# A change to a kernel

A Trainium2 kernel in Tile for eight cores. Each change is traced through the code before it is run; then its result is given, and at the end why.

## The inputs

From the reference program:

~~~python
kernel_name = 'mk_vit_tower_d1_tok_img1024_r4_4554fd'
~~~

The reference program's inputs, by name, type and shape, before any split over the cores:

~~~text
x: bfloat16 [16, 5, 128, 128]
L0_tok_W: bfloat16 [320, 256]
L0_tok_gamma: bfloat16 [256]
L0_attn_Wq: bfloat16 [256, 1024]
L0_attn_Wk: bfloat16 [256, 1024]
L0_attn_Wv: bfloat16 [256, 1024]
L0_attn_Wg: bfloat16 [256, 1024]
L0_attn_Wa: bfloat16 [256, 16]
L0_attn_ba: bfloat16 [16]
L0_attn_Wo: bfloat16 [1024, 256]
L0_attn_gn_w: bfloat16 [1024]
L0_attn_gn_b: bfloat16 [1024]
L0_ffn_w_router: bfloat16 [256, 8]
L0_ffn_w1: bfloat16 [8, 256, 1024]
L0_ffn_b1: bfloat16 [8, 1024]
L0_ffn_w2: bfloat16 [8, 1024, 256]
L0_ffn_b2: bfloat16 [8, 256]
~~~

## The kernel

This version passes the check below.

~~~python
import contextlib
import ml_dtypes
import numpy as np
from concourse import bass, mybir
from concourse.libnrt import PhysicalAddress, get_dma_mask_from_physical, logical_to_physical_core_id
AF = mybir.ActivationFunctionType
ALU = mybir.AluOpType
BF = mybir.dt.bfloat16
F32 = mybir.dt.float32
ALL = (mybir.EngineType.PE, mybir.EngineType.Activation, mybir.EngineType.DVE, mybir.EngineType.Pool, mybir.EngineType.SP)
C = 96
def input_shard_spec():
    return {"x": (("core_a", "core_b", "hbm"), None, None, None)}
def kernel(tc, ins, outs):
    nc = tc.nc
    full = lambda a: a[tuple(slice(None) for _ in a.shape)]
    ins = {k: full(a) for k, a in ins.items()}
    out = full(outs[0])
    x = ins["x"]
    ii = np.arange(128)
    ident_np = np.eye(128, dtype=np.float32)
    bones_np = np.kron(np.eye(2, dtype=np.float32), np.full((64, 64), 1.0 / 128, np.float32))
    icol_np = (1 + ii[:, None]).astype(np.float32)
    mask_np = np.where(ii[:, None] > ii[None, :], np.float32(-1e30), np.float32(0.0))
    tri_np = (ii[:, None] <= ii[None, :]).astype(np.float32)
    iota_np = np.broadcast_to(1 + ii[None, :], (128, 128)).astype(np.float32)
    cf_d = nc.inline_tensor(np.concatenate([ident_np, bones_np, icol_np, np.tile(np.kron(np.eye(8), np.ones((8, 1))), (2, 1))], axis=1).astype(np.float32), name="cst_f")
    cb_d = nc.inline_tensor(
        np.concatenate([ident_np, mask_np, mask_np, tri_np, iota_np, np.ones((128, 128), np.float32), np.roll(ident_np, 64, axis=1)], axis=1).astype(ml_dtypes.bfloat16),
        name="cst_b",
    )
    with (
        tc.manual_schedule(engines={mybir.EngineType.PE, mybir.EngineType.Activation, mybir.EngineType.DVE, mybir.EngineType.Pool, mybir.EngineType.SP}),
        tc.sbuf_pool(name="const", bufs=1) as cp,
        tc.sbuf_pool(name="wts", bufs=1) as wp,
        tc.sbuf_pool(name="act", bufs=1) as ap,
        tc.sbuf_pool(name="work", bufs=3) as wk,
        tc.tile_pool(name="dram", bufs=2, space=bass.MemoryType.DRAM) as dp,
        tc.psum_pool(name="psA", bufs=3) as psA,
        tc.psum_pool(name="psC", bufs=1) as psC,
        contextlib.ExitStack() as late,
    ):
        psB_cm = tc.psum_pool(name="psB", bufs=2)
        psB = psB_cm.__enter__()
        pd = {}
        def switch_psum():
            psB_cm.__exit__(None, None, None)
            pd["D"] = late.enter_context(tc.psum_pool(name="psD", bufs=2, reuse_waits="tile"))
        xt = ap.tile([80, 2, 2048], BF, name="xt", tag="th")
        wt = wp.tile([80, 4, 256], BF, name="wt")
        cb = cp.tile([128, 896], BF, name="cb")
        cf = cp.tile([128, 265], F32, name="cf")
        gam = cp.tile([128, 256], BF, name="gam")
        warm = cp.tile([128, 512], BF, name="warm")
        nc.vector.memset(warm[:], 0.0)
        engs = [nc.sync, nc.scalar]
        wsrc = ins["L0_tok_W"].rearrange("(ci j) d -> ci j d", j=8)
        def load_x(b, c, g, eng):
            src = x[b, c].rearrange("(hp i) w -> i hp w", i=8)
            dst = xt[g * 40 + c * 8 : g * 40 + c * 8 + 8, b].rearrange("p (hp w) -> p hp w", w=128)
            eng.dma_start(out=dst[:, :, 0 : 128 - g], in_=src[:, :, g:128])
        nc.gpsimd.dma_start(out=gam[:], in_=ins["L0_tok_gamma"].unsqueeze(0).to_broadcast([128, 256]))
        for g in range(2):
            nc.gpsimd.dma_start(out=wt[g * 40 : g * 40 + 40], in_=wsrc[:, g::2, :])
        for b in range(2):
            for c in range(5):
                for g in range(2):
                    load_x(b, c, g, nc.gpsimd if b == 1 and c == 4 else (nc.sync, nc.scalar)[g])
        nc.scalar.dma_start(out=cb[:], in_=cb_d[:, :])
        wa = wp.tile([128, 2, 32], BF, name="wa")
        nc.vector.memset(wa[:], 0.0)
        wa_n = wp.tile([128, 2, 16], BF, name="wa_n")
        ba_p = cp.tile([1, 32], BF, name="ba_p")
        nc.vector.memset(ba_p[:], 0.0)
        ba_n = cp.tile([1, 16], BF, name="ba_n")
        nc.gpsimd.dma_start(out=wa_n[:], in_=ins["L0_attn_Wa"].rearrange("(k p) n -> p k n", p=128))
        nc.gpsimd.dma_start(out=ba_n[:], in_=ins["L0_attn_ba"].unsqueeze(0))
        for par in range(2):
            nc.gpsimd.tensor_copy(wa[:, :, 8 * par : 8 * par + 8], wa_n[:, :, par::2])
            nc.gpsimd.tensor_copy(ba_p[:, 8 * par : 8 * par + 8], ba_n[:, par::2])
        nc.gpsimd.dma_start(out=cf[:], in_=cf_d[:, :])
        vec = cp.tile([80, 128], BF, name="vec")
        nc.gpsimd.dma_start(out=vec[0:64, :], in_=ins["L0_ffn_b1"].rearrange("e (m p) -> (e m) p", p=128))
        nc.gpsimd.dma_start(out=vec[64:72, :], in_=ins["L0_attn_gn_w"].rearrange("(m p) -> m p", p=128))
        nc.gpsimd.dma_start(out=vec[72:80, :], in_=ins["L0_attn_gn_b"].rearrange("(m p) -> m p", p=128))
        wr_b = cp.tile([128, 2, 8], BF, name="wr_b")
        nc.gpsimd.dma_start(out=wr_b[:], in_=ins["L0_ffn_w_router"].rearrange("(k p) n -> p k n", p=128))
        b2_b = cp.tile([8, 256], BF, name="b2_b")
        nc.gpsimd.dma_start(out=b2_b[:], in_=ins["L0_ffn_b2"][:, :])
        wq = {}
        for nm in ("Wq", "Wk", "Wv", "Wg"):
            wq[nm] = wp.tile([128, 2, 1024], BF, name="w_" + nm)
            nc.sync.dma_start(out=wq[nm][:], in_=ins["L0_attn_" + nm].rearrange("(k p) n -> p k n", p=128))
        wo = wp.tile([128, 8, 256], BF, name="wo")
        w1 = wp.tile([128, 8, 2, 1024], BF, name="w1")
        w2 = wp.tile([128, 8, 8, 256], BF, name="w2")
        def load_late():
            nc.sync.dma_start(out=wo[:], in_=ins["L0_attn_Wo"].rearrange("(m p) n -> p m n", p=128))
            for e in range(8):
                nc.sync.dma_start(out=w1[:, e], in_=ins["L0_ffn_w1"][e].rearrange("(k p) n -> p k n", p=128))
                nc.sync.dma_start(out=w2[:, e], in_=ins["L0_ffn_w2"][e].rearrange("(m p) n -> p m n", p=128))
        identf, bones, icol, hmask = cf[:, 0:128], cf[:, 128:256], cf[:, 256:257], cf[:, 257:265]
        identb, maskb, tri = cb[:, 0:128], cb[:, 128:384].rearrange("p (a c) -> p a c", a=2), cb[:, 384:512]
        iota, onesb, rollb = cb[:, 512 : 512 + C], cb[:, 640:768], cb[:, 768:896]
        nhalf = cp.tile([128, 8], F32, name="nhalf")
        nc.gpsimd.memset(nhalf[:], -0.5)
        LR = ap.tile([128, 2, 2, 256], BF, name="LR")
        pc6 = ap.tile([64, 8, 2, 256], BF, name="pc6", tag="D1")
        nc.vector.memset(pc6[:, 0:6], 1.0)
        nc.vector.memset(pc6[:, 6:8], 0.0)
        for a_ in range(2):
            nc.vector.memset(pc6[:, 6 + a_, 0, 128 * a_ + 64 : 128 * a_ + 128], -1e30)
            nc.vector.memset(pc6[:, 6 + a_, 1, 128 * a_ : 128 * a_ + 64], 1.0)
        ones = cp.tile([64, 256], F32, name="ones")
        nc.vector.memset(ones[:], 1.0)
        gnw = cp.tile([128, 2, 8], F32, name="gnw")
        b1f = cp.tile([128, 8, 8], F32, name="b1f")
        wrf = cp.tile([128, 2, 8], F32, name="wrf")
        def prep_vec():
            vps = psA.tile([128, 80], BF, name="vps", tag="ps")
            nc.tensor.transpose(vps[:], vec[:], identb[0:80, 0:80])
            nc.vector.tensor_copy(b1f[:].rearrange("p e m -> p (e m)"), vps[:, 0:64])
            nc.vector.tensor_scalar_mul(gnw[:].rearrange("p a m -> p (a m)"), vps[:, 64:80], 0.5)
        h = ap.tile([128, 4, 256], F32, name="h")
        xnT = ap.tile([128, 2, 512], BF, name="xnT")
        qk = ap.tile([128, 8, 2, 512], BF, name="qk")
        v = ap.tile([128, 4, 1024], BF, name="v")
        th = ap.tile([128, 8, 512], BF, name="th")
        oT = ap.tile([128, 8, 512], BF, name="oT", tag="oT")
        D = {0: ap.tile([128, 16, 384], BF, name="D0", tag="D0")}
        def rstd(dst, var):
            nc.gpsimd.tensor_tensor(dst, var, nhalf[:, 0:1], ALU.pow)
        def center_router():
            cps = psA.tile([128, 8], F32, name="cps", tag="ps")
            for k in range(2):
                nc.tensor.matmul(cps[:], onesb, wr_b[:, k, :], start=(k == 0), stop=(k == 1))
            for k in range(2):
                nc.vector.scalar_tensor_tensor(wrf[:, k, :], cps[:], -1.0 / 256, wr_b[:, k, :], ALU.mult, ALU.add)
        def act_table(fn):
            d_ = wk.tile([128, 1], F32, name="dummy", bufs=1)
            nc.scalar.activation(d_[:], warm[:, 0:1], fn)
        def warm_pe(n, late=False):
            wps = psC.tile([128, 512], F32, name="wmp", tag="acc")
            for _ in range(n):
                nc.tensor.matmul(wps[:], warm[:, 0:128], warm[:], start=True, stop=True)
        emb = {}
        def embed_mm(b):
            e2_ps = psB.tile([128, 2, 512], F32, name="e_ps", tag="psb")
            for i in range(2):
                for s in range(4):
                    nc.tensor.matmul(e2_ps[:, i, 0:256], xt[:, b, i * 1024 + 2 * s : i * 1024 + 2 * s + 1017 : 8], wt[:, s, :], start=(s == 0), stop=(s == 3))
            emb[b] = e2_ps
        def embed_st(b):
            st = wk.tile([128, 2, 6], F32, name="st", bufs=2)
            for i in range(2):
                nc.vector.bn_stats(st[:, i], emb[b][:, i, 0:256])
            emb[b] = emb[b], st
        def embed_front(b):
            e2_ps, st = emb[b]
            mv = wk.tile([128, 2, 2], F32, name="mv", bufs=2)
            ve = wk.tile([128, 2], F32, name="ve", bufs=2)
            us = []
            for i in range(2):
                nc.vector.bn_aggr(mv[:, i], st[:, i])
            for i in range(2):
                u = wk.tile([128, 256], F32, name="u", tag="u", bufs=4)
                us.append(u)
                nc.vector.scalar_tensor_tensor(u[:], e2_ps[:, i, 0:256], mv[:, i, 0:1], gam[:], ALU.subtract, ALU.mult)
            nc.vector.tensor_scalar_add(ve[:], mv[:, :, 1], 1e-5)
            st2 = wk.tile([128, 2, 6], F32, name="st2", bufs=2)
            mv2 = wk.tile([128, 2, 2], F32, name="mv2", bufs=2)
            w_ = wk.tile([128, 2], F32, name="w_", bufs=2)
            for i in range(2):
                nc.vector.bn_stats(st2[:, i], us[i][:])
            for i in range(2):
                nc.vector.bn_aggr(mv2[:, i], st2[:, i])
            nc.vector.scalar_tensor_tensor(w_[:], ve[:], 1e-5, mv2[:, :, 1], ALU.mult, ALU.add)
            r1 = wk.tile([128, 2], F32, name="r1", bufs=2)
            s2 = wk.tile([128, 2], F32, name="s2", bufs=2)
            nc.gpsimd.tensor_tensor(s2[:], w_[:], nhalf[:, 0:2], ALU.pow)
            nc.gpsimd.tensor_tensor(r1[:], ve[:], nhalf[:, 0:2], ALU.pow)
            emb[b] = us, mv2, s2, r1
        def embed_back(b):
            us, mv2, s2, r1 = emb[b]
            xns = []
            for i in range(2):
                xn = wk.tile([128, 256], BF, name="xn")
                xns.append(xn)
                nc.vector.tensor_scalar(xn[:], us[i][:], mv2[:, i, 0:1], s2[:, i : i + 1], ALU.subtract, ALU.mult)
            x_ps = psA.tile([128, 2, 2, 128], BF, name="x_ps", tag="ps")
            for i in range(2):
                for k in range(2):
                    nc.tensor.transpose(x_ps[:, k, i, :], xns[i][:, k * 128 : k * 128 + 128], identb)
            (nc.scalar.copy if b == 0 else nc.vector.tensor_copy)(xnT[:, :, b * 256 : b * 256 + 256], x_ps[:].rearrange("p k i c -> p k (i c)"))
            for i in range(2):
                nc.gpsimd.tensor_scalar_mul(h[:, 2 * b + i, :], us[i][:], r1[:, i : i + 1])
        scr = dp.tile([2, 16, 8, 2, 256], BF, name="scr")
        def decay_prep(b):
            q = slice(32 * b, 32 * b + 32)
            a_ps = psA.tile([64, 256], F32, name="a_ps", tag="ps")
            for k in range(2):
                nc.tensor.matmul(a_ps[q], wa[:, k, :], xnT[:, k, b * 256 : b * 256 + 256], start=(k == 0), stop=False)
            nc.tensor.matmul(a_ps[q], ba_p[:], cb[0:1, 640:768].unsqueeze(1).to_broadcast([1, 2, 128]), start=False, stop=True)
            sp = wk.tile([64, 256], F32, name="sp", bufs=1)
            nc.scalar.activation(sp[q], a_ps[q], AF.Softplus)
            return sp
        def decay_chain(b, sp):
            q = slice(32 * b, 32 * b + 32)
            cum = wk.tile([64, 256], F32, name="cum", bufs=1)
            nc.vector.tensor_tensor_scan(cum[q], ones[q], sp[q], 0.0, ALU.mult, ALU.add)
            res = wk.tile([64, 256], F32, name="res", tag="sp", bufs=1)
            eng = nc.vector if b == 0 else nc.gpsimd
            eng.tensor_copy(pc6[q, 0, 0], cum[q])
            eng.tensor_tensor(res[q], cum[q], pc6[q, 0, 0], ALU.subtract)
            eng.tensor_copy(pc6[q, 1, 0], res[q])
            eng.tensor_tensor(res[q], res[q], pc6[q, 1, 0], ALU.subtract)
            eng.tensor_copy(pc6[q, 2, 0], res[q])
            if b == 0:
                decay_fin(b)
        def decay_fin(b):
            q = slice(32 * b, 32 * b + 32)
            nc.vector.tensor_scalar_mul(pc6[q, 3:6, 1], pc6[q, 0:3, 0], -1.0)
            nc.sync.dma_start(out=scr[b], in_=pc6[32 * b : 32 * b + 16])
            nc.sync.dma_start(out=LR[:, b].rearrange("p l x -> p (l x)"), in_=scr[b].rearrange("h k l x -> (h k) (l x)"))
        Lh = {}
        def l_build(b, i, eng):
            Lh[b, i] = wk.tile([128, 256], BF, name="Lh", bufs=8)
            eng.tensor_scalar_mul(Lh[b, i][:], LR[:, b, 0, :], hmask[:, i : i + 1])
        def qk_mm(b, mp):
            bs = slice(b * 256, b * 256 + 256)
            p = psB.tile([128, 2, 512], F32, name="qk_ps", tag="psb")
            for j in range(2):
                m = 2 * mp + j
                for i, nm in enumerate(("Wq", "Wk")):
                    for k in range(2):
                        nc.tensor.matmul(p[:, j, i * 256 : i * 256 + 256], wq[nm][:, k, m * 128 : m * 128 + 128], xnT[:, k, bs], start=(k == 0), stop=(k == 1))
            nc.scalar.activation(qk[:, 2 * mp : 2 * mp + 2, :, bs], p[:].rearrange("p j (i x) -> p j i x", i=2), AF.Silu)
        def qk1_mm(m, tag="ps"):
            p = (psA if tag == "ps" else pd["D"]).tile([128, 512], F32, name="qk1_ps", tag=tag)
            for i, nm in enumerate(("Wq", "Wk")):
                for k in range(2):
                    nc.tensor.matmul(p[:, i * 256 : i * 256 + 256], wq[nm][:, k, m * 128 : m * 128 + 128], xnT[:, k, 256:512], start=(k == 0), stop=(k == 1))
            tq = wk.tile([128, 512], F32, name="tq", bufs=2)
            nc.scalar.activation(tq[:], p[:], AF.Tanh, scale=0.5)
            qk1[m] = p, tq
        qk1 = {}
        def qk1_st(m):
            p, tq = qk1[m]
            nc.vector.scalar_tensor_tensor(qk[:, m, :, 256:512], tq[:].rearrange("p (i x) -> p i x", i=2), 1.0, p[:].rearrange("p (i x) -> p i x", i=2), ALU.add, ALU.mult)
        def v_mm(t, hf, eng=None, tag="ps"):
            p = (psA if tag == "ps" else pd["D"]).tile([128, 512], F32, name="v_ps", tag=tag)
            for k in range(2):
                nc.tensor.matmul(p[:], xnT[:, k, t * 128 : t * 128 + 128], wq["Wv"][:, k, hf * 512 : hf * 512 + 512], start=(k == 0), stop=(k == 1))
            (nc.scalar.copy if eng else nc.vector.tensor_copy)(v[:, t, hf * 512 : hf * 512 + 512], p[:])
        def g_mm(b, m, tag="ps"):
            bs = slice(b * 256, b * 256 + 256)
            p = (psA if tag == "ps" else pd["D"]).tile([128, 512], F32, name="g_ps", tag=tag)
            for k in range(2):
                nc.tensor.matmul(p[:, 0:256], wq["Wg"][:, k, m * 128 : m * 128 + 128], xnT[:, k, bs], start=(k == 0), stop=(k == 1))
            nc.scalar.activation(th[:, m, bs], p[:, 0:256], AF.Tanh, scale=0.5)
        def d_pair(b, i):
            if b not in D:
                D[b] = ap.tile([128, 16, 384], BF, name="D1", tag="D1")
            dps = [psA.tile([128, 512], F32, name="dps", tag="ps") for _ in range(2)]
            for g in range(2):
                for j in range(2):
                    q = slice(64 * j, 64 * j + 64)
                    dg = dps[j][:].rearrange("p (a c) -> p a c", c=256)[:, :, 64 * (j ^ g) : 64 * (j ^ g) + 64]
                    nc.tensor.matmul(dg, (rollb if g else identb)[q, :], maskb[q, :, q], start=(g == 0), stop=False, skip_group_check=True)
            Lt, Rt = Lh[b, i], LR[:, b, 1]
            for a in range(2):
                for j in range(2):
                    q = slice(64 * j, 64 * j + 64)
                    nc.tensor.matmul(dps[j][:, 256 * a : 256 * a + 256 - 128 * a], Lt[q, 128 * a : 128 * a + 128], Rt[q, 128 * a : 256], start=False, stop=a == 1, skip_group_check=True)
            for j in range(2):
                nc.scalar.activation(D[b][:, 2 * i + j, :], dps[j][:, 0:384], AF.Exp)
        ost = {}
        As, Sp = {}, {}
        def att_s0(b, m):
            bs = slice(b * 256, b * 256 + 256)
            if m == 0:
                ost[b] = wk.tile([128, 8, 6], F32, name="ost", bufs=2)
            if b == 0:
                sps2 = psB.tile([128, 2, 512], F32, name="sps", tag="psb")
                sps = [sps2[:, 0], sps2[:, 1], sps2]
            else:
                sps = [pd["D"].tile([128, 512], F32, name="sps1", tag="pse") for _ in range(2)]
            for hh in range(2):
                ps_ = slice(64 * hh, 64 * hh + 64)
                q_ = qk[ps_, m, 0, bs]
                k_ = qk[ps_, m, 1, bs]
                nc.tensor.matmul(sps[hh][:, 0:256], k_[:, 0:128], q_, start=True, stop=True)
                nc.tensor.matmul(sps[hh][:, 256:384], k_[:, 128:256], q_[:, 128:256], start=True, stop=True)
            As[b, m] = sps
        def att_s(b, m):
            att_s0(b, m)
            att_a(b, m)
        def att_a(b, m, hs=(0, 1)):
            if 0 in hs:
                Sp[b, m] = As[b, m]
                As[b, m] = wk.tile([128, 2, 384], BF, name="A", bufs=4)
            sps, A = Sp[b, m], As[b, m]
            if b == 0:
                nc.vector.tensor_tensor(A[:], sps[2][:, :, 0:384], D[b][:, 2 * m : 2 * m + 2, :], ALU.mult)
            else:
                for hh in hs:
                    nc.vector.tensor_tensor(A[:, hh], sps[hh][:, 0:384], D[b][:, 2 * m + hh, :], ALU.mult)
        def att_o(b, m, st=True):
            bs = slice(b * 256, b * 256 + 256)
            A = As[b, m]
            ops = (psC if b == 0 else psA).tile([128, 512], F32, name="ops", tag="acc" if b == 0 else "ps")
            for hh in range(2):
                hd = 2 * m + hh
                po = slice(64 * hh, 64 * hh + 64)
                nc.tensor.matmul(ops[po, 0:256], v[:, 2 * b, hd * 64 : hd * 64 + 64], A[:, hh, 0:256], start=True, stop=False, skip_group_check=True)
                nc.tensor.matmul(ops[po, 128:256], v[:, 2 * b + 1, hd * 64 : hd * 64 + 64], A[:, hh, 256:384], start=False, stop=True, skip_group_check=True)
            nc.scalar.copy(oT[:, m, bs], ops[:, 0:256])
            if st:
                att_t(b, m)
        def att_t(b, m):
            nc.vector.bn_stats(ost[b][:, m, :], oT[:, m, b * 256 : b * 256 + 256])
        gn_st = {}
        def gn_a(b, g):
            bs = slice(b * 256, b * 256 + 256)
            ms = slice(4 * g, 4 * g + 4)
            o3 = ost[b][:, ms].rearrange("p m (e s) -> p e m s", s=3)
            Y = wk.tile([128, 2, 4, 2], F32, name="Y", bufs=2)
            nc.vector.tensor_copy(Y[:, :, :, 0], o3[:, :, :, 1])
            msq = wk.tile([128, 2, 4], F32, name="msq", bufs=2)
            nc.vector.tensor_tensor(msq[:], o3[:, :, :, 1], o3[:, :, :, 1], ALU.mult)
            nc.vector.scalar_tensor_tensor(Y[:, :, :, 1], o3[:, :, :, 2], 1.0 / 128, msq[:], ALU.mult, ALU.add)
            gn_st[b, g] = Y
        def gn_b(b, g):
            Y = gn_st[b, g]
            gps = psA.tile([128, 4, 2], F32, name="gps", tag="ps")
            for e in range(2):
                nc.tensor.matmul(gps[:].rearrange("p m s -> p (m s)"), bones, Y[:, e].rearrange("p m s -> p (m s)"), start=(e == 0), stop=(e == 1))
            gn_st[b, g] = gps
        def gn_b2(b, g):
            gps = gn_st[b, g]
            gm = wk.tile([128, 4, 2], F32, name="gm", bufs=2)
            nc.vector.tensor_copy(gm[:], gps[:])
            gv = wk.tile([128, 4], F32, name="gv", bufs=2)
            nc.vector.tensor_tensor(gv[:], gm[:, :, 0], gm[:, :, 0], ALU.mult)
            nc.vector.scalar_tensor_tensor(gv[:], gm[:, :, 1], 1e-5 if b == 0 else 16e-5, gv[:], ALU.add, ALU.subtract)
            gr = wk.tile([128, 4], F32, name="gr", bufs=2)
            nc.gpsimd.tensor_tensor(gr[:], gv[:], nhalf[:, 0:4], ALU.pow)
            mg = wk.tile([128, 4], F32, name="mg", bufs=2)
            nc.vector.tensor_tensor(mg[:], gm[:, :, 0], gnw[:, 0, 4 * g : 4 * g + 4], ALU.mult)
            gn_st[b, g] = mg, gr
        def gn_c(b, g):
            ms = slice(4 * g, 4 * g + 4)
            mg, gr = gn_st[b, g]
            gs = wk.tile([128, 4], F32, name="gs", bufs=2)
            nc.vector.tensor_tensor(gs[:], gr[:], gnw[:, 0, ms], ALU.mult)
            gb = wk.tile([128, 4], F32, name="gb", bufs=2)
            nc.vector.tensor_tensor(gb[:], gr[:], mg[:], ALU.mult)
            nc.vector.tensor_tensor(gb[:], gnw[:, 1, ms], gb[:], ALU.subtract)
            gn_st[b, g] = gs, gb
        def gn_m(b, g, i, act=False):
            bs = slice(b * 256, b * 256 + 256)
            gs, gb = gn_st[b, g]
            m = 4 * g + i
            on = wk.tile([128, 256], BF, name="on")
            if act:
                nc.scalar.activation(on[:], oT[:, m, bs], AF.Identity, bias=gb[:, i : i + 1], scale=gs[:, i : i + 1])
            else:
                nc.vector.tensor_scalar(on[:], oT[:, m, bs], gs[:, i : i + 1], gb[:, i : i + 1], ALU.mult, ALU.add)
            ons[b, m] = on
        def gn_g(b, g, i):
            bs = slice(b * 256, b * 256 + 256)
            m = 4 * g + i
            nc.vector.scalar_tensor_tensor(oT[:, m, bs], th[:, m, bs], 1.0, ons[b, m][:], ALU.add, ALU.mult)
        ons = {}
        def gn_ms(b, g, r, acts=()):
            for i in r:
                gn_m(b, g, i, i in acts)
                if i - 1 in r:
                    gn_g(b, g, i - 1)
            gn_g(b, g, r[-1])
        x2 = ap.tile([128, 4, 256], BF, name="x2")
        wgt = ap.tile([128, 4, 8], BF, name="wgt")
        sel = ap.tile([128, 4, 8], BF, name="sel")
        pm = ap.tile([128, 4, 8], F32, name="pm")
        pmb = ap.tile([128, 4, 8], BF, name="pmb")
        rt = {}
        def router_wo(b, g):
            if g == 0:
                rt[b] = pd["D"].tile([128, 2, 256], F32, name="wo_ps", tag="psd" if b == 0 else "pse")
            p = rt[b]
            for m in range(4 * g, 4 * g + 4):
                for i in range(2):
                    t = 2 * b + i
                    nc.tensor.matmul(p[:, i], oT[:, m, t * 128 : t * 128 + 128], wo[:, m, :], start=(m == 0 and i == 0), stop=(m == 7), skip_group_check=True)
        rr = {}
        def r_a0(b):
            p = rt[b]
            for i in range(2):
                t = 2 * b + i
                nc.vector.tensor_tensor(h[:, t, :], p[:, i], h[:, t, :], ALU.add)
        def r_a(b):
            st = wk.tile([128, 2, 6], F32, name="st", bufs=2)
            xp = (psA if b else pd["D"]).tile([128, 2, 2, 128], F32, name="xp", tag="ps" if b else "psd")
            for i in range(2):
                for k in range(2):
                    nc.tensor.transpose(xp[:, i, k, :], h[:, 2 * b + i, k * 128 : k * 128 + 128], identf)
            mv = wk.tile([128, 2, 2], F32, name="mv", bufs=2)
            ve = wk.tile([128, 2], F32, name="ve", bufs=2)
            xTt = wk.tile([128, 2, 2, 128], F32, name="xTt", bufs=1)
            xT0, xT1 = xTt[:, 0], xTt[:, 1]
            for i in range(2):
                nc.vector.bn_stats(st[:, i], h[:, 2 * b + i, :])
            for i in range(2):
                nc.vector.bn_aggr(mv[:, i], st[:, i])
            nc.vector.tensor_copy(xTt[:], xp[:])
            nc.vector.tensor_scalar_add(ve[:], mv[:, :, 1], 1e-5)
            r1 = wk.tile([128, 2], F32, name="r1", bufs=2)
            nc.gpsimd.tensor_tensor(r1[:], ve[:], nhalf[:, 0:2], ALU.pow)
            rr[b] = mv, r1, (xT0, xT1)
        def r_b(b):
            mv, r1, xTf = rr[b]
            lp = (psA if b else pd["D"]).tile([128, 2, 8], F32, name="lp", tag="ps" if b else "psd")
            for i in range(2):
                for k in range(2):
                    nc.tensor.matmul(lp[:, i], xTf[i][:, k, :], wrf[:, k, :], start=(k == 0), stop=(k == 1))
            rr[b] = mv, r1, lp
        def r_c(b):
            mv, r1, lp = rr[b]
            ts = slice(2 * b, 2 * b + 2)
            lg = lp
            mx = wk.tile([128, 2, 8], F32, name="mx", bufs=1)
            for i in range(2):
                nc.vector.max(mx[:, i], lg[:, i])
            dd = wk.tile([128, 2, 8], F32, name="dd", bufs=1)
            nc.vector.tensor_tensor(dd[:], lg[:], mx[:, :, 0:1].to_broadcast([128, 2, 8]), ALU.subtract)
            nc.vector.memset(mx[:, :, 2:8], 3e38)
            rep = wk.tile([128, 2, 8], F32, name="rep", bufs=1)
            for i in range(2):
                nc.vector.match_replace(rep[:, i], mx[:, i], lg[:, i], 3.2e38)
            nc.vector.tensor_tensor(sel[:, ts, :], rep[:], lg[:], ALU.not_equal)
            nmr = wk.tile([128, 2], F32, name="nmr", bufs=1)
            nc.vector.scalar_tensor_tensor(nmr[:], mv[:, :, 0], -1.0, r1[:], ALU.mult, ALU.mult)
            nc.scalar.activation(x2[:, 2 * b, :], h[:, 2 * b, :], AF.Identity, bias=nmr[:, 0:1], scale=r1[:, 0:1])
            nc.gpsimd.tensor_scalar(x2[:, 2 * b + 1, :], h[:, 2 * b + 1, :], mv[:, 1, 0:1], r1[:, 1:2], ALU.subtract, ALU.mult)
            nc.vector.tensor_tensor(dd[:], dd[:], r1[:].unsqueeze(2).to_broadcast([128, 2, 8]), ALU.mult)
            tt = wk.tile([128, 2, 8], F32, name="tt", bufs=1)
            nc.scalar.activation(tt[:], dd[:], AF.Tanh, scale=0.5)
            rt[b] = tt
        def r_d(b):
            ts = slice(2 * b, 2 * b + 2)
            pp = (psA if b else psC).tile([128, 2, 8], F32, name="pp", tag="ps" if b else "acc")
            nc.tensor.matmul(pp[:, 0], tri, sel[:, 2 * b, :], start=True, stop=True)
            nc.tensor.matmul(pp[:, 1], tri, sel[:, 2 * b + 1, :], start=True, stop=False)
            nc.tensor.matmul(pp[:, 1], onesb, sel[:, 2 * b, :], start=False, stop=True)
            nc.vector.tensor_tensor(pm[:, ts, :], pp[:], sel[:, ts, :], ALU.mult)
            rr[b] = pp
            Pm = ap.tile([128, 16 * C + 2048], BF, name="P", tag=f"D{b}")
            P[b] = Pm[:, 0 : 16 * C].rearrange("p (t e c) -> p t e c", t=2, e=8)
            PB[b] = Pm[:, 16 * C :].rearrange("p (e x) -> p e x", e=8)
            ex_p(b, 0, nc.vector)
            for e in range(1, 8):
                ex_p(b, e, nc.vector if e == 1 else nc.gpsimd)
            nc.vector.tensor_copy(pmb[:, ts, :], pm[:, ts, :])
            nc.vector.tensor_reduce(cmax[:, b : b + 1], rr[b][:, 1], mybir.AxisListType.X, ALU.max)
            if b == 1:
                nc.vector.tensor_scalar(flag[:], cmax[:, 0:1], cmax[:, 1:2], float(C), ALU.max, ALU.is_gt)
        def pos_rows(b):
            tp = psA.tile([8, 2, 128], BF, name="tp", tag="ps")
            for tt in range(2):
                nc.tensor.transpose(tp[:, tt], pmb[:, 2 * b + tt, :], identb)
            pT = wk.tile([8, 256], BF, name="pT", bufs=1)
            nc.vector.tensor_copy(pT[:], tp[:].rearrange("p t x -> p (t x)"))
            sc = dp.tile([1, 2048], BF, name="sc")
            nc.sync.dma_start(out=sc[0].rearrange("(e x) -> e x", e=8), in_=pT[:])
            nc.sync.dma_start(out=PB[b].rearrange("p e x -> p (e x)"), in_=sc[:].to_broadcast([128, 2048]))
        def router_weights(b):
            ts = slice(2 * b, 2 * b + 2)
            tt = rt[b]
            dn = wk.tile([128, 2, 8], F32, name="dn", bufs=1)
            nc.vector.tensor_scalar(dn[:], tt[:], -1.0, 1.0, ALU.mult, ALU.add)
            nc.vector.reciprocal(dn[:], dn[:])
            ex = wk.tile([128, 2, 8], F32, name="ex", bufs=1)
            se = wk.tile([128, 2], F32, name="se", bufs=1)
            nc.vector.scalar_tensor_tensor(ex[:], tt[:], 1.0, dn[:], ALU.add, ALU.mult)
            nc.vector.tensor_reduce(se[:], ex[:], mybir.AxisListType.X, ALU.add)
            nc.vector.reciprocal(se[:], se[:])
            nc.vector.tensor_tensor(ex[:], ex[:], sel[:, ts, :], ALU.mult)
            nc.vector.tensor_tensor(wgt[:, ts, :], ex[:], se[:].unsqueeze(2).to_broadcast([128, 2, 8]), ALU.mult)
        P, PT, PB, acc, wTs = {}, {}, {}, {}, {}
        cmax = cp.tile([128, 2], F32, name="cmax")
        flag = cp.tile([128, 1], mybir.dt.int32, name="flag")
        def overflow(tag):
            pt = lambda shape, dt: pd["D"].tile(shape, dt, name="ovp", tag=tag)
            fv = nc.values_load(flag[127:128, 0:1], engines=ALL, min_val=0, max_val=1)
            with tc.If(fv > 0, label="ov"):
                xT2 = ap.tile([128, 2, 512], BF, name="xT2", tag="oT")
                for t in range(4):
                    xps = pt([128, 2, 128], BF)
                    for k in range(2):
                        nc.tensor.transpose(xps[:, k], x2[:, t, k * 128 : k * 128 + 128], identb)
                    nc.vector.tensor_copy(xT2[:, :, t * 128 : t * 128 + 128], xps[:])
                wov = wk.tile([128, 4, 8], F32, name="wov", bufs=1)
                nc.vector.scalar_tensor_tensor(wov[:], pm[:], float(C), wgt[:], ALU.is_gt, ALU.mult)
                hD = ap.tile([128, 8, 512], BF, name="hD", tag="th")
                with tc.For_i(0, 8, 1) as e:
                    for m in range(8):
                        hps = pt([128, 512], F32)
                        for k in range(2):
                            nc.tensor.matmul(hps[:], w1[:, bass.ds(e, 1), k, m * 128 : m * 128 + 128].rearrange("p a n -> p (a n)"), xT2[:, k, :], start=(k == 0), stop=(k == 1))
                        nc.scalar.activation(hD[:, m, :], hps[:], AF.Gelu_apprx_tanh, bias=b1f[:, bass.ds(e, 1), m])
                    for t in range(4):
                        yps = pt([128, 256], F32)
                        for m in range(8):
                            nc.tensor.matmul(yps[:], hD[:, m, t * 128 : t * 128 + 128], w2[:, bass.ds(e, 1), m, :].rearrange("p a n -> p (a n)"), start=(m == 0), stop=(m == 7))
                        nc.vector.scalar_tensor_tensor(h[:, t, :], yps[:], wov[:, t, bass.ds(e, 1)], h[:, t, :], ALU.mult, ALU.add)
        def dispatch(b):
            acc[b] = psC.tile([128, 512], F32, name="acc", tag="acc")[:].rearrange("p (t d) -> p t d", t=2)
            wps = psA.tile([8, 2, 128], BF, name="wps", tag="ps")
            for tt in range(2):
                nc.tensor.transpose(wps[:, tt], wgt[:, 2 * b + tt, :], identb)
            wT = wk.tile([8, 2, 128], BF, name="wT", bufs=2)
            nc.vector.tensor_copy(wT[:], wps[:])
            wTs[b] = wT
        def dispatch2(b):
            wT = wTs[b]
            for tt in range(2):
                nc.tensor.matmul(acc[b][:, tt], wT[:, tt], b2_b[:], start=(tt == 0), stop=False, skip_group_check=True)
        def ex_p(b, e, eng):
            for tt in range(2):
                t = 2 * b + tt
                eng.tensor_scalar(P[b][:, tt, e, :], iota, pm[:, t, e : e + 1], None, ALU.is_equal)
        xg, hT = {}, {}
        def ex_pt(b, e2):
            PT[b, e2] = wk.tile([C, 2, 256], BF, name="PT", bufs=2)
            nc.vector.tensor_scalar(PT[b, e2][:], PB[b][0:C, 2 * e2 : 2 * e2 + 2, :], icol[0:C], None, ALU.is_equal)
        def ex_gather(b, e, act=False):
            gp = psA.tile([128, 2, C], F32, name="gp", tag="ps")
            for k in range(2):
                for tt in range(2):
                    nc.tensor.matmul(gp[:, k], x2[:, 2 * b + tt, k * 128 : k * 128 + 128], P[b][:, tt, e, :], start=(tt == 0), stop=(tt == 1))
            xg[b, e] = wk.tile([128, 2, C], BF, name="xg")
            (nc.scalar.copy if act else nc.vector.tensor_copy)(xg[b, e][:], gp[:])
        def ex_w1(b, e, hf):
            hp = pd["D"].tile([128, 4, 128], F32, name="hp", tag="pse" if b == 1 and e % 2 else "psd")
            if hf == 0:
                hT[b, e] = wk.tile([128, 8, C], BF, name="hT")
            for m in range(4):
                for k in range(2):
                    c0 = (4 * hf + m) * 128
                    nc.tensor.matmul(hp[:, m, 0:C], w1[:, e, k, c0 : c0 + 128], xg[b, e][:, k], start=(k == 0), stop=(k == 1))
            for m in range(4):
                nc.scalar.activation(hT[b, e][:, 4 * hf + m, :], hp[:, m, 0:C], AF.Gelu_apprx_tanh, bias=b1f[:, e, 4 * hf + m : 4 * hf + m + 1])
        ys = {}
        def ex_w2(b, e):
            yp = psA.tile([C, 512], F32, name="yp", tag="ps")
            for m in range(8):
                nc.tensor.matmul(yp[:, 0:256], hT[b, e][:, m, :], w2[:, e, m, :], start=(m == 0), stop=(m == 7))
            for tt in range(2):
                nc.tensor.matmul(yp[:, 256:257], P[b][:, tt, e, :], wgt[:, 2 * b + tt, e : e + 1], start=(tt == 0), stop=(tt == 1))
            ys[b, e] = wk.tile([C, 256], BF, name="y")
            nc.vector.tensor_scalar(ys[b, e][:], yp[:, 0:256], yp[:, 256:257], None, ALU.mult)
        def ex_scatter(b, e):
            for tt in range(2):
                nc.tensor.matmul(acc[b][:, tt], PT[b, e // 2][:, e % 2, tt * 128 : tt * 128 + 128], ys[b, e][:], start=False, stop=(e == 7), skip_group_check=True)
        def expert_step(b, i, hook=lambda s: None):
            if i < 8:
                if i < 7 and (b, i) != (0, 0):
                    ex_gather(b, i + 1, b == 0 and i < 4)
                ex_w1(b, i, 0)
                if (b, i) == (0, 0):
                    ex_gather(b, 1, True)
                hook(0)
                ex_w1(b, i, 1)
            if 1 <= i < 8 and i % 2 == 1 and (b, i) != (1, 1):
                ex_pt(b, i // 2)
            if (b, i) == (1, 2):
                dispatch2(b)
            if i >= 2 and (b, i) != (1, 8):
                ex_scatter(b, i - 2)
            hook(1)
            if b == 1 and i == 0:
                router_weights(b)
            if 1 <= i <= 8:
                ex_w2(b, i - 1)
            if (b, i) == (1, 8):
                ex_scatter(b, i - 2)
            if b == 1 and i == 1:
                dispatch(b)
                ex_pt(b, 0)
            hook(2)
        ov = out.rearrange("b s d -> (b s) d").rearrange("(r t p) d -> p r t d", r=8, p=128)
        def finish(b):
            mine = [ap.tile([128, 256], BF, name=f"mine{b}{tt}") for tt in range(2)]
            ev = ap.tile([128, 2, 8, 256], BF, name=f"every{b}", tag="qk" if b == 0 else "v")
            every = [ev[:, 0], ev[:, 1]]
            if b == 1:
                nc.gpsimd.memset(ev[:], 0.0)
            for tt in range(2):
                if b == 0:
                    nc.gpsimd.tensor_copy(mine[tt][:], h[:, tt, :])
                else:
                    nc.vector.tensor_tensor(mine[tt][:], acc[b][:, tt], h[:, 2 * b + tt, :], ALU.add)
            if b == 0:
                with tc.collective(replica_groups=[list(range(8))], shared_outs=[ev[:]], sems=2) as cc:
                    for tt in range(2):
                        cc.remote_dma_broadcast_einops(every[tt], mine[tt][:], remote_sem=cc.sems[tt], repeat="R p f -> S p R f")
                    for tt in range(2):
                        cc.wait_inc(cc.sems[tt], 16, acquire=[every[tt]])
            else:
                pieces = [(tt, slice(64 * q, 64 * q + 64)) for tt in range(2) for q in range(2)]
                with tc.collective(replica_groups=[list(range(8))], shared_outs=[ev[:]], sems=4) as cc:
                    for arm in tc.SwitchCoreId([mybir.EngineType.Pool]):
                        lg = arm.logical % 128
                        near = [logical_to_physical_core_id(lg - lg % 8 + q, arm.pa.node_id, trn_type="TRN2") for q in range(8)]
                        pa = PhysicalAddress.from_phys(near[0])
                        mask = get_dma_mask_from_physical(arm.pa.phys, near[0])
                        arrivals = sum(bin(get_dma_mask_from_physical(q, near[0])).count("1") for q in near)
                        for n, (tt, ps) in enumerate(pieces):
                            cc.remote_dma(every[tt][ps, lg % 8], mine[tt][ps], remote_sem=cc.sems[n], pid=pa.pnc, routing_id=arm.pa.rid, dma_engine_mask=mask)
                        if lg % 8 == 0:
                            for n, (tt, ps) in enumerate(pieces):
                                cc.wait_inc(cc.sems[n], arrivals, acquire=[every[tt][ps]])
                for n, (tt, ps) in enumerate(pieces):
                    (nc.scalar if n % 2 == 0 else nc.sync).dma_start(out=ov[ps, :, 2 * b + tt], in_=every[tt][ps])
                return
            for tt in range(2):
                nc.sync.dma_start(out=ov[:, :, 2 * b + tt], in_=every[tt])
        act_table(AF.Softplus)
        warm_pe(11)
        embed_mm(0)
        embed_st(0)
        warm_pe(5)
        embed_mm(1)
        embed_front(0)
        warm_pe(4)
        embed_back(0)
        embed_st(1)
        embed_front(1)
        warm_pe(2)
        sp0 = decay_prep(0)
        qk_mm(0, 0)
        qk_mm(0, 1)
        decay_chain(0, sp0)
        qk_mm(0, 2)
        embed_back(1)
        qk_mm(0, 3)
        center_router()
        prep_vec()
        qk_mm(1, 0)
        for hf in range(2):
            v_mm(0, hf)
        sp1 = decay_prep(1)
        for hf in range(2):
            v_mm(1, hf)
        act_table(AF.Exp)
        decay_chain(1, sp1)
        for m in range(4):
            g_mm(0, m)
        for i in range(6):
            l_build(0, i, nc.vector)
        for i in range(10):
            if i < 8:
                d_pair(0, i)
            if i < 2:
                l_build(0, i + 6, nc.vector)
                warm_pe(2)
            if i == 2:
                decay_fin(1)
                load_late()
            if 2 <= i < 6:
                g_mm(0, i + 2)
            if 3 <= i < 8:
                l_build(1, i - 3, nc.gpsimd)
            if i == 7:
                gn_b(0, 0)
                gn_b2(0, 0)
            if 1 <= i < 9:
                att_s(0, i - 1)
            if i == 8:
                d_pair(1, 0)
            if i >= 2:
                att_o(0, i - 2)
            if i == 5:
                gn_a(0, 0)
        switch_psum()
        v_mm(2, 0, 1, "pse")
        d_pair(1, 1)
        warm_pe(2)
        gn_c(0, 0)
        gn_a(0, 1)
        gn_b(0, 1)
        gn_m(0, 0, 0)
        gn_b2(0, 1)
        for i in range(5, 8):
            l_build(1, i, nc.gpsimd)
        gn_m(0, 0, 1)
        for i in range(2):
            gn_g(0, 0, i)
        for i in range(2, 4):
            gn_m(0, 0, i)
        for i in range(2, 4):
            gn_g(0, 0, i)
        v_mm(3, 0, 1, "pse")
        warm_pe(1)
        d_pair(1, 2)
        router_wo(0, 0)
        gn_c(0, 1)
        gn_ms(0, 1, range(0, 4), (1, 3))
        qk1_mm(2, "pse")
        d_pair(1, 3)
        warm_pe(1)
        router_wo(0, 1)
        qk1_st(2)
        d_pair(1, 4)
        v_mm(2, 1, 1, "pse")
        r_a0(0)
        r_a(0)
        d_pair(1, 5)
        v_mm(3, 1, 1, "pse")
        d_pair(1, 6)
        r_b(0)
        d_pair(1, 7)
        act_table(AF.Gelu_apprx_tanh)
        warm_pe(2)
        r_c(0)
        r_d(0)
        att_s0(1, 0)
        warm_pe(2)
        ex_gather(0, 0)
        pos_rows(0)
        warm_pe(1)
        att_a(1, 0)
        router_weights(0)
        gpos = [(0, 2), (1, 2), (2, 1), (2, 2), (3, 1), (3, 2), (4, 0), (4, 1)]
        def hook0(i):
            def f(s):
                n = 2 * i + s
                if s < 2:
                    if 0 < n < 9:
                        att_o(1, n - 1, False)
                    if n < 7:
                        att_s(1, n + 1)
                    if 1 < n < 10:
                        att_t(1, n - 2)
                if (i, s) == (0, 2):
                    dispatch(0)
                if (i, s) == (1, 2):
                    dispatch2(0)
                if s < 2 and n < 5:
                    qk1_mm(n + 3)
                    qk1_st(n + 3)
                if (i, s) in gpos:
                    g_mm(1, gpos.index((i, s)))
                if (i, s) == (2, 2):
                    gn_a(1, 0)
                if (i, s) == (3, 0):
                    gn_b(1, 0)
                    gn_b2(1, 0)
                if (i, s) == (3, 2):
                    gn_c(1, 0)
                    gn_ms(1, 0, range(0, 2))
                if (i, s) == (4, 0):
                    gn_ms(1, 0, range(2, 4))
                if (i, s) == (4, 1):
                    gn_a(1, 1)
                if (i, s) == (4, 2):
                    router_wo(1, 0)
                if (i, s) == (4, 2):
                    gn_b(1, 1)
                    gn_b2(1, 1)
                if (i, s) == (5, 0):
                    gn_c(1, 1)
                    gn_ms(1, 1, range(0, 2))
                if (i, s) == (5, 2):
                    gn_ms(1, 1, range(2, 4))
                if (i, s) == (6, 1):
                    router_wo(1, 1)
                if (i, s) == (6, 2):
                    r_a0(1)
                    r_a(1)
                if (i, s) == (7, 0):
                    r_b(1)
                if (i, s) == (7, 0):
                    r_c(1)
                if (i, s) == (7, 1):
                    r_d(1)
                if (i, s) == (7, 2):
                    pos_rows(1)
            return f
        for i in range(8):
            expert_step(0, i, hook0(i))
        ex_gather(1, 0)
        expert_step(0, 8)
        expert_step(1, 0)
        expert_step(0, 9)
        nc.vector.tensor_tensor(h[:, 0:2, :], acc[0], h[:, 0:2, :], ALU.add)
        for i in range(1, 10):
            expert_step(1, i, lambda s: overflow('pse') if (i, s) == (2, 0) else None)
            if i == 2:
                finish(0)
        finish(1)
~~~

## The check

Each version is built for the chip and then run in the instruction-level simulator with its race detector on. The run must end, and the outputs must be finite and agree with the reference within bounds. A version can fail by a data race, a semaphore race, a deadlock, NaN or inf, wrong values, a read of memory that it has not written, or a refusal by the build. The simulator fills memory that was never written with NaN and refuses most reads of bytes that still belong to an earlier tile. Tile gives a tile its slot at its first write; tiles of one tag take their slots in the order in which the code first writes them, while other ready work may be reordered; a deadlock over slots is found when the kernel is built.

## Change 1, to the kernel above

~~~diff
--- before.py
+++ after.py
@@ -140,7 +140,7 @@
             d_ = wk.tile([128, 1], F32, name="dummy", bufs=1)
             nc.scalar.activation(d_[:], warm[:, 0:1], fn)
         def warm_pe(n, late=False):
-            wps = psC.tile([128, 512], F32, name="wmp", tag="acc")
+            wps = (psA if late else psC).tile([128, 512], F32, name="wmp", tag="ps" if late else "acc")
             for _ in range(n):
                 nc.tensor.matmul(wps[:], warm[:, 0:128], warm[:], start=True, stop=True)
         emb = {}
@@ -408,11 +408,14 @@
             ve = wk.tile([128, 2], F32, name="ve", bufs=2)
             xTt = wk.tile([128, 2, 2, 128], F32, name="xTt", bufs=1)
             xT0, xT1 = xTt[:, 0], xTt[:, 1]
+            if b:
+                nc.vector.tensor_copy(xTt[:], xp[:])
             for i in range(2):
                 nc.vector.bn_stats(st[:, i], h[:, 2 * b + i, :])
+            if b == 0:
+                nc.vector.tensor_copy(xTt[:], xp[:])
             for i in range(2):
                 nc.vector.bn_aggr(mv[:, i], st[:, i])
-            nc.vector.tensor_copy(xTt[:], xp[:])
             nc.vector.tensor_scalar_add(ve[:], mv[:, :, 1], 1e-5)
             r1 = wk.tile([128, 2], F32, name="r1", bufs=2)
             nc.gpsimd.tensor_tensor(r1[:], ve[:], nhalf[:, 0:2], ALU.pow)
@@ -667,8 +670,6 @@
             if i == 2:
                 decay_fin(1)
                 load_late()
-            if 2 <= i < 6:
-                g_mm(0, i + 2)
             if 3 <= i < 8:
                 l_build(1, i - 3, nc.gpsimd)
             if i == 7:
@@ -679,38 +680,42 @@
             if i == 8:
                 d_pair(1, 0)
             if i >= 2:
-                att_o(0, i - 2)
+                att_o(0, i - 2, i < 9)
             if i == 5:
                 gn_a(0, 0)
+            if i == 8:
+                warm_pe(2, True)
+        gn_c(0, 0)
+        gn_m(0, 0, 0)
+        att_t(0, 7)
         switch_psum()
+        g_mm(0, 4, "pse")
+        g_mm(0, 5, "pse")
+        d_pair(1, 1)
+        gn_a(0, 1)
+        gn_m(0, 0, 1)
         v_mm(2, 0, 1, "pse")
-        d_pair(1, 1)
-        warm_pe(2)
-        gn_c(0, 0)
-        gn_a(0, 1)
         gn_b(0, 1)
-        gn_m(0, 0, 0)
         gn_b2(0, 1)
         for i in range(5, 8):
             l_build(1, i, nc.gpsimd)
-        gn_m(0, 0, 1)
+        warm_pe(1)
         for i in range(2):
             gn_g(0, 0, i)
         for i in range(2, 4):
             gn_m(0, 0, i)
         for i in range(2, 4):
             gn_g(0, 0, i)
-        v_mm(3, 0, 1, "pse")
-        warm_pe(1)
         d_pair(1, 2)
+        g_mm(0, 6, "pse")
+        g_mm(0, 7, "pse")
         router_wo(0, 0)
         gn_c(0, 1)
         gn_ms(0, 1, range(0, 4), (1, 3))
-        qk1_mm(2, "pse")
+        v_mm(3, 0, 1, "pse")
         d_pair(1, 3)
         warm_pe(1)
         router_wo(0, 1)
-        qk1_st(2)
         d_pair(1, 4)
         v_mm(2, 1, 1, "pse")
         r_a0(0)
@@ -720,15 +725,16 @@
         d_pair(1, 6)
         r_b(0)
         d_pair(1, 7)
+        qk1_mm(2, "pse")
+        warm_pe(1)
+        r_c(0)
         act_table(AF.Gelu_apprx_tanh)
-        warm_pe(2)
-        r_c(0)
         r_d(0)
+        warm_pe(1, True)
         att_s0(1, 0)
-        warm_pe(2)
         ex_gather(0, 0)
         pos_rows(0)
-        warm_pe(1)
+        qk1_st(2)
         att_a(1, 0)
         router_weights(0)
         gpos = [(0, 2), (1, 2), (2, 1), (2, 2), (3, 1), (3, 2), (4, 0), (4, 1)]
@@ -770,13 +776,12 @@
                     gn_b2(1, 1)
                 if (i, s) == (5, 0):
                     gn_c(1, 1)
-                    gn_ms(1, 1, range(0, 2))
                 if (i, s) == (5, 2):
-                    gn_ms(1, 1, range(2, 4))
+                    gn_ms(1, 1, range(0, 4))
                 if (i, s) == (6, 1):
                     router_wo(1, 1)
+                    r_a0(1)
                 if (i, s) == (6, 2):
-                    r_a0(1)
                     r_a(1)
                 if (i, s) == (7, 0):
                     r_b(1)
~~~

### Trace

**Step 1. The diff by hunk.**
- `warm_pe`: with `late=True` its tile moves from `psC`/`acc` to `psA`/`ps`.
- `r_a`: for b=1 the copy into `xTt` goes ahead of `bn_stats`; for b=0 it goes between `bn_stats` and `bn_aggr`.
- Attention loop: `g_mm(0, 4..7)` leaves; `att_o(0, 7)` no longer calls `att_t`; at i=8 there is `warm_pe(2, True)`.
- After the loop: `gn_c(0,0)`, `gn_m(0,0,0)` and `att_t(0,7)` run before `switch_psum()`. `g_mm(0,4..7)` now use `pse`. `v_mm(3,0)` moves later.
- `qk1_mm(2, "pse")` moves to just before `r_c(0)`, and `qk1_st(2)` to just after `pos_rows(0)`. Some warm-ups move.
- Hooks: `gn_ms(1,1,range(0,4))` runs whole at (5,2); `r_a0(1)` moves to (6,1).

**Step 2. PSUM banks.** Before the switch there are `psA` 3 banks, `psC` 1 and `psB` 2 × 2, which makes 8. After the switch `psD` holds tags `psd` and `pse`, two one-bank slots each, so again 8. `[128, 512]` F32 is 2048 bytes, exactly one bank, so the late warm tile fits a `ps` slot. The total does not change.

**Step 3. Late warm-up at i=8.** Does the extra `ps` tile block anything? The two `dps` tiles of `d_pair(1, 0)` are read by `AF.Exp` on ScalarE, which depends on nothing after the warm-up. `gps` of i=7 was read by `gn_b2(0, 0)` in the same trip. The warm tile has no reader, so its slot frees when its matmuls end. It closes there.

**Step 4. GroupNorm of b=0.** `gn_c(0,0)` needs `mg, gr`, set by `gn_b2(0, 0)` at i=7, which is earlier. `gn_a(0,1)` reads `ost[0][:, 4:8]`. Columns 4 to 6 are written by `att_o(0, 4..6)` with `st` true, since `i < 9` holds for i=6, 7, 8. Column 7 comes from the explicit `att_t(0, 7)` ahead of `gn_a(0, 1)`. All four are written.

**Step 5. The moved `g_mm`.** Who writes `th[:, 4:8, 0:256]` before `gn_g(0, 1, i)` reads it? `g_mm(0,4)` and `g_mm(0,5)` follow the switch, and `g_mm(0,6)` and `g_mm(0,7)` stand before `gn_ms(0, 1, ...)`. Each `pse` tile is released by a tanh on ScalarE. The `pse` order is g4, g5, v(2,0), g6, g7, v(3,0), v(2,1), v(3,1), each with a ScalarE reader issued right after its matmuls. None holds its slot on later work.

**Step 6. `on` slots.** `on` has 3 buffers. `gn_m(0,0,0)` and `gn_m(0,0,1)` hold two until the two `gn_g` calls; then tiles 2 and 3 follow. `gn_ms(1,1,range(0,4))` runs m0, m1, g0, m2, g1, m3, g2, g3, with at most two live. This closes.

**Step 7. `qk1_mm(2, "pse")`.** How long does it hold its slot? It writes `p`, then ScalarE reads it into `tq`. `p` is read again in `qk1_st(2)`: `nc.vector.scalar_tensor_tensor(qk[:, m, :, 256:512], tq..., 1.0, p..., ALU.add, ALU.mult)`. The slot cannot go to another tile before that VectorE instruction completes.

Slots at this point: `v_mm(3, 1, 1, "pse")` has one, call it S1, freed by its ScalarE copy. The `p` of qk1 then takes the other, S0.

Next in `pse` order comes `att_s0(1, 0)`: `sps = [pd["D"].tile([128, 512], F32, name="sps1", tag="pse") for _ in range(2)]`. The hh=0 matmuls first write tile a, which takes S1. The hh=1 matmuls first write tile b. Tile a is read only by `att_a(1, 0)`, later still, so S1 is not free, and tile b must have S0. Three live tiles meet two slots. The hh=1 matmul on TensorE therefore waits for `qk1_st(2)`.

**Step 8. Can VectorE reach `qk1_st(2)`?** The code between is:

`att_s0(1, 0)`, `ex_gather(0, 0)`, `pos_rows(0)`, `qk1_st(2)`.

`ex_gather(0, 0)` has `act=False`, so its copy `xg[b, e][:] <- gp[:]` is `nc.vector.tensor_copy`, and `gp` is written by TensorE matmuls that come after the hh=1 matmul. `pos_rows(0)` likewise does `nc.vector.tensor_copy(pT[:], tp[:]...)`, after transposes that come later on TensorE. Both copies precede `qk1_st(2)` on VectorE.

The cycle is:
- TensorE: hh=1 of `att_s0(1,0)` waits for `qk1_st(2)` to free S0.
- VectorE: `qk1_st(2)` is behind the `xg` copy.
- The `xg` copy waits for the `gp` matmuls, which are behind hh=1 on TensorE.

**Step 9. Could reordering open the cycle?** `qk1_st(2)` needs only `p` and `tq`, so a scheduler free to lift it over the `xg` copy would escape. The kernel opens `tc.manual_schedule` with PE, Activation, DVE, Pool and SP all named, which reads as the written order being kept on each of them. The Trainium skill describes VectorE's queue as strict FIFO and matmuls as starting and completing in program order, so nothing at run time opens it either.

Before the change `qk1_st(2)` stood after `router_wo(0, 1)`, well ahead of `att_s0(1, 0)`, so both `pse` slots could free in order.

**Step 10. Remaining places.** In `r_a`, for either b, the copy follows the transposes into `xp` and precedes `r_b`. `r_a0(1)` at (6,1) follows `router_wo(1, 1)` in the same hook, and `r_a(1)` follows at (6,2). `qk[:, 2]` for b=1 is first read by `att_s(1, 2)` in the hook at n=1, after `qk1_st(2)`. `warm_pe(1)` before `r_c(0)` takes `acc` with no reader, ahead of `pp` in `r_d(0)`. No second fault appears.

**Step 11. Weighing.** The slot cycle of steps 7 to 9 needs no unlucky timing: the two `sps1` tiles and qk1's `p` are live together on two `pse` slots, and the release stands behind work that TensorE issues later. The forecast is a deadlock over slots, most likely found while the kernel is built. What remains in doubt is only whether VectorE's written order is truly kept.

Verdict before the run: it deadlocks (chance of passing: 8 in 100).

### Result

The version deadlocked.

~~~text
concourse.bass_interp.DeadlockException: Deadlock detected!
Tile sps1_1026 (needed by I-1029, InstMatmult from kernel.py::292) is waiting for a slot of tag 'pse' of pool 'psD' (bufs=2); all of that tag's slots are held by qk1_ps_970, sps1_1025.
If the tiles on a line above must be live at the same time, raise bufs= for their tag or give some of them another tag.
Core 0, ins I-1030, InstMatmult from kernel.py::293 deadlocked waiting for instruction I-1029, InstMatmult from kernel.py::292 to start in instruction I-1030
Core 0, ins I-1032, InstMatmult from kernel.py::543 deadlocked waiting for instruction I-1030, InstMatmult from kernel.py::293 to start in instruction I-1032
Core 0, ins I-1033, InstMatmult from kernel.py::543 deadlocked waiting for instruction I-1032, InstMatmult from kernel.py::543 to start in instruction I-1033
Core 0, ins I-1034, InstMatmult from kernel.py::543 deadlocked waiting for instruction I-1033, InstMatmult from kernel.py::543 to start in instruction I-1034
Core 0, ins I-1037, InstTensorCopy from kernel.py::545 deadlocked waiting for instruction I-1035, InstMatmult from kernel.py::543 to complete in instruction I-1037
Core 0, ins I-1037, InstTensorCopy from kernel.py::545 deadlocked waiting for instruction I-1033, InstMatmult from kernel.py::543 to complete in instruction I-1037
Core 0, ins I-1039, InstMatmult from kernel.py::473 deadlocked waiting for instruction I-1035, InstMatmult from kernel.py::543 to start in instruction I-1039
Core 0, ins I-1039, InstMatmult from kernel.py::473 deadlocked waiting for instruction I-1032, InstMatmult from /opt
~~~

## Trying a fix

Steps 7 to 9 found this cycle: qk1_ps_970 and sps1_1025 hold both 'pse' slots, sps1_1026 waits in I-1029, and the copy I-1037 from line 545 stands ahead of qk1_st(2) on VectorE. The repair moves qk1_st(2) directly ahead of att_s0(1, 0).

~~~diff
--- before.py
+++ after.py
@@ -732,8 +732,8 @@
         r_d(0)
         warm_pe(1, True)
+        qk1_st(2)
         att_s0(1, 0)
         ex_gather(0, 0)
         pos_rows(0)
-        qk1_st(2)
         att_a(1, 0)
         router_weights(0)
~~~

qk1_st(2) now follows r_d(0), whose VectorE inputs come from TensorE work issued before att_s0(1, 0), and its tanh precedes r_c(0) on ScalarE. The slot of p therefore frees without any later matmul, and sps1 gets two slots. No buffer or bank is added. The hooks pair each qk1_mm with its qk1_st. The remaining risk is a second fault in the moved g_mm calls or around switch_psum(), hidden by the first; none was found. Chance of passing: 90 in 100.

The patched version passed the check.

The run confirms that the kernel completes and matches the reference once `qk1_st(2)` stands directly ahead of `att_s0(1, 0)`; the patched version was not run on a chip. The patch cures the fault. It gives up the change's placing of `qk1_st(2)` behind the copies of `ex_gather(0, 0)` and `pos_rows(0)`. By the code, moving `att_s0(1, 0)` behind `pos_rows(0)`, still after `qk1_st(2)`, would also open the cycle.

## Why change 1 failed

The rule, from the code and the message, is that a slot's release must not be ordered behind the tile that waits for the slot. The message does not print `qk1_st(2)`; that link comes from the code's order under `tc.manual_schedule`. In the original kernel `qk1_st(2)` stood after `router_wo(0, 1)`, ahead of `att_s0(1, 0)`, and that order protected these lines.

On a chip. The build stops while the instructions are being ordered, so no program exists and nothing reaches a chip.

The trace in hindsight. Steps 7 and 8 decided it, and both hold: three live tiles meet two slots, and the release stands behind the `xg` copy. Step 9 rested on a guess, that `tc.manual_schedule` "reads as the written order being kept"; the result agrees with it, since VectorE did not lift `qk1_st(2)` over the copy. That settles the doubt left in step 11. The patched version passed with the rest of the change in place, which agrees with the trace naming no second fault.

To carry over. When a change moves the last reader of a pool's tile later in a kernel with a written schedule, count the tiles of that tag first written before the new place. If one of them needs the reader's slot, check that neither the reader nor any work ahead of it on its engine waits, directly or through other engines, for the instruction that needs the slot or for one queued behind it.
